# A change to a kernel

A Trainium2 kernel in Tile for eight cores. Each change is traced through the code before it is run; then its result is given, and at the end why.

## The inputs

From the reference program:

~~~python
kernel_name = 'mk_flamingo_gated_d1_seqx_r4_7c1413'
~~~

The reference program's inputs, by name, type and shape, before any split over the cores:

~~~text
x: bfloat16 [4, 512, 512]
ctx_2048: bfloat16 [4, 512, 512]
mask_Bx1xS2_ff0: bfloat16 [4, 1, 512]
g_xattn: bfloat16 [1]
g_ffn: bfloat16 [1]
L0_ffn_router: bfloat16 [512, 8]
L0_ffn_w_up_gate: bfloat16 [8, 512, 704]
L0_ffn_w_down: bfloat16 [8, 352, 512]
L0_ffn_shared_w_up_gate: bfloat16 [512, 2816]
L0_ffn_shared_w_down: bfloat16 [1408, 512]
~~~

## The kernel

This version passes the check below.

~~~python
import numpy as np
import ml_dtypes
import concourse.bass as bass
from concourse import mybir
from concourse.replica_groups import get_cc_xor_peer_info
BF = mybir.dt.bfloat16
F32 = mybir.dt.float32
ACT = mybir.ActivationFunctionType
OP = mybir.AluOpType
AX = mybir.AxisListType
GROUPS = [list(range(8))]
P = 128
D = 512
NE = 8
HID = 352
JS = 1408
CAP = 640
CT = 52
NCH = -(-P // CT)
PIECES = [(t, h, h + 256) for t in range(2) for h in (0, 256)]
EPS_LN = 1e-5
EPS_Q = 1e-12
FP8_MAX = 448.0
def input_shard_spec():
    return {
        "x": (("core_a", "core_b"), "hbm", None),
        "ctx_2048": (("core_a", "core_b"), None, None),
        "mask_Bx1xS2_ff0": (("core_a", "core_b"), None, None),
    }
def _consts(nc):
    c = np.zeros((P, 128 * 3 + NCH * CT), dtype=np.float32)
    c[:, 0:128] = np.eye(P)
    c[:, 128:256] = np.triu(np.ones((P, P)), 1)
    c[:, 256:384] = 1.0
    c[:, 384:] = np.arange(1, NCH * CT + 1)[None, :]
    cb = nc.inline_tensor(c.astype(ml_dtypes.bfloat16), name="const_bf")
    cf = nc.inline_tensor(np.eye(P, dtype=np.float32), name="const_f32")
    sel = np.zeros((8, 8, 128), dtype=np.float32)
    for p in range(8):
        sel[p, :p, :] = 1.0
    cs = nc.inline_tensor(sel.reshape(64, 128).astype(ml_dtypes.bfloat16), name="const_sel")
    return cb, cf, cs
def kernel(tc, ins, outs):
    nc = tc.nc
    V, S, G, T, Y = nc.vector, nc.scalar, nc.gpsimd, nc.tensor, nc.sync
    x_d = ins["x"].rearrange("b (t p) d -> p (b t) d", p=P)
    ctx_d = ins["ctx_2048"].rearrange("b (k p) d -> p (b k) d", p=P)
    bias_d = ins["mask_Bx1xS2_ff0"].rearrange("b o d -> (b o) d")
    router_d = ins["L0_ffn_router"].rearrange("(k p) e -> p k e", p=P)
    wug_d, wd_d = ins["L0_ffn_w_up_gate"], ins["L0_ffn_w_down"]
    swug_d, swd_d = ins["L0_ffn_shared_w_up_gate"], ins["L0_ffn_shared_w_down"]
    out_d = outs[0].rearrange("b s d -> (b s) d")
    cb_d, cf_d, cs_d = _consts(nc)
    def sync_dep(a, b):
        tc.add_manual_dep(
            a.ins, b.ins.name,
            mybir.DependencyInfo(mybir.DependencyClass.Sync, mybir.DependencyReason.DATA),
            reason="keep the DMA queue clear for the exchange")
    EP, EA, EV, EG = mybir.EngineType.PE, mybir.EngineType.Activation, mybir.EngineType.DVE, mybir.EngineType.Pool
    with tc.sbuf_pool(name="wts", bufs=1) as wp, tc.sbuf_pool(name="sb", bufs=1) as sb, \
            tc.sbuf_pool(name="rot", bufs=4) as rot, \
            tc.psum_pool(name="acc", bufs=1) as pacc, tc.psum_pool(name="mm", bufs=6) as pmm:
        def mm(name):
            return pmm.tile([P, 512], F32, name=name, tag="mm")
        def tl(name, shape, dt=F32, tag=None):
            return sb.tile(shape, dt, name=name, tag=tag or name)
        mxx, mxc, cnt = tl("mxx", [P, 1]), tl("mxc", [P, 1]), tl("cnt", [1, NE], BF)
        axx, axc, cnta = tl("axx", [P, 8, 1]), tl("axc", [P, 8, 1]), tl("cnta", [8, NE], BF)
        yo = tl("yo", [P, 2, D], BF)
        every = tl("every", [P, 7, 2, D], BF)
        with tc.collective(replica_groups=GROUPS, shared_outs=[axx[:], axc[:], cnta[:], every[:]], sems=3 + len(PIECES)) as cc, \
                tc.manual_schedule(engines={EP, EA, EV, EG}):
            sems = list(cc.sems)
            gx = tl("gx", [P, 2], BF)
            S.dma_start(out=gx[:, 0:1], in_=ins["g_xattn"][:].partition_broadcast(P))
            S.dma_start(out=gx[:, 1:2], in_=ins["g_ffn"][:].partition_broadcast(P))
            x = tl("x", [P, 2, D], BF)
            for t in range(2):
                Y.dma_start(out=x[:, t, :], in_=x_d[:, t, :])
            ca = tl("ca", [P, 2, 4, D], BF, "B")
            ctx, aC = ca[:, 0], ca[:, 1]
            for h in range(2):
                Y.dma_start(out=ctx[:, 2 * h:2 * h + 2, :], in_=ctx_d[:, 2 * h:2 * h + 2, :])
            idf = tl("idf", [P, P])
            Y.dma_start(out=idf[:], in_=cf_d[:])
            bias = tl("bias", [P, D], BF)
            Y.dma_start(out=bias[:], in_=bias_d.flatten().partition_broadcast(P))
            cb = tl("cb", [P, 384 + NCH * CT], BF)
            Y.dma_start(out=cb[:], in_=cb_d[:])
            idb, tri, ones, iota1 = cb[:, 0:128], cb[:, 128:256], cb[:, 256:384], cb[:, 384:384 + CT]
            router = tl("router", [P, 4, NE], BF)
            Y.dma_start(out=router[:], in_=router_d)
            swug = wp.tile([P, 4, 2 * JS], BF, name="swug")
            swd = wp.tile([P, 11, D], BF, name="swd")
            wug = wp.tile([P, 4, NE * 704 + 32], BF, name="wug")
            wd = wp.tile([P, NE, 3, D], BF, name="wd")
            swug_v = swug_d.rearrange("(k p) m -> p k m", p=P)
            V.memset(wug[:, :, NE * 704:], 0.0)
            def load_su(a, b):
                return [Y.dma_start(out=swug[:, :, a:b], in_=swug_v[:, :, a:b])]
            def load_e(e):
                return [
                    Y.dma_start(out=wug[:, :, e * 704:(e + 1) * 704], in_=wug_d[e].rearrange("(k p) m -> p k m", p=P)),
                    Y.dma_start(out=wd[:, e, 0:2, :], in_=wd_d[e, 0:256, :].rearrange("(k p) d -> p k d", p=P)),
                    Y.dma_start(out=wd[0:96, e, 2, :], in_=wd_d[e, 256:352, :]),
                ]
            load_su(0, 704)
            epsb = tl("epsb", [P, 1])
            V.memset(epsb[:], EPS_LN)
            onesf = tl("onesf", [P, P])
            V.memset(onesf[:], 1.0)
            S.preload_act_table(ACT.Sqrt)
            heb = [tl(f"he{i}", [P, 3, 2, 64], BF) for i in range(3)]
            Pw = tl("Pw", [P, 2, 4, 2, 64], BF)
            for h in heb:
                V.memset(h[:], 0.0)
            V.memset(Pw[:], 0.0)
            st, mv, rstd, xn = tl("st", [P, 2, 6]), tl("mv", [P, 2, 2]), tl("rstd", [P, 2]), tl("xn", [P, 2, D], F32, "A")
            pmx, dg = tl("pmx", [P, 2]), tl("dg", [P, 2, P])
            for t in range(2):
                V.bn_stats(st[:, t, :], x[:, t, :])
                V.bn_aggr(mv[:, t, :], st[:, t, :])
                S.activation(rstd[:, t:t + 1], mv[:, t, 1:2], ACT.Sqrt, bias=epsb[:])
            for t in range(2):
                V.reciprocal(rstd[:, t:t + 1], rstd[:, t:t + 1])
                V.tensor_scalar(xn[:, t, :], x[:, t, :], mv[:, t, 0:1], rstd[:, t:t + 1], op0=OP.subtract, op1=OP.mult)
            V.tensor_reduce(out=pmx[:, 0:1], in_=xn[:], axis=AX.XY, op=OP.max, apply_absolute_value=True)
            for h in range(2):
                S.activation(aC[:, 2 * h:2 * h + 2, :], ctx[:, 2 * h:2 * h + 2, :], ACT.Abs)
            def spread_a(w):
                V.tensor_scalar(dg[:, w, :], idf[:], pmx[:, w:w + 1], None, op0=OP.mult)
                p1 = mm(f"p1{w}")
                T.matmul(p1[:, 0:128], onesf[:], dg[:, w, :], start=True, stop=True)
                return p1
            def spread_b(p1, dst, out, sem):
                V.tensor_reduce(out=dst[:], in_=p1[:, 0:128], axis=AX.X, op=OP.max)
                inc = cc.remote_dma_broadcast_einops(out[:], dst[:], remote_sem=sem, repeat="R p f -> S p R f")
                trig = cc.last_trigger
                cc.wait_inc(sem, inc, acquire=[out[:]])
                return trig
            def warm(n):
                w = mm(f"warm{n}")
                for _ in range(n):
                    T.matmul(w[:], idb, aC[:, 0, :], start=True, stop=True)
            xnT = [mm("xnT0"), mm("xnT1")]
            for j in range(4):
                for t in range(2):
                    T.transpose(xnT[j // 2][:, (j % 2) * 256 + t * 128:(j % 2) * 256 + t * 128 + 128],
                                xn[:, t, j * 128:(j + 1) * 128], idf[:])
            aX = tl("aX", [P, 2, D], BF)
            for j in range(2):
                S.activation(aX[:, j, :], xnT[j][:], ACT.Abs)
            tg = tl("tg", [P, 2])
            S.preload_act_table(ACT.Silu)
            S.activation(tg[:], gx[:], ACT.Tanh)
            bg, xb = tl("bg", [P, D]), tl("xb", [P, 2, D])
            S.activation(bg[:], bias[:], ACT.Copy, scale=tg[:, 0:1])
            xq, cq = tl("xq", [P, 4, 256], BF), tl("cq", [P, 4, D], BF, "C")
            mX, mC = tl("mX", [P, 2, D], BF), tl("mC", [P, 4, D], BF)
            nidb = tl("nidb", [P, P], BF)
            p1x = spread_a(0)
            S.preload_act_table(ACT.Sqrt)
            f1, f2 = tl("f1", [P, 2, D], BF), tl("f2", [P, D], BF)
            V.tensor_tensor(f1[:], aC[:, 0:2, :], aC[:, 2:4, :], op=OP.max)
            V.tensor_tensor(f2[:], f1[:, 0, :], f1[:, 1, :], op=OP.max)
            trigx = spread_b(p1x, mxx, axx, sems[0])
            V.tensor_reduce(out=pmx[:, 1:2], in_=f2[:], axis=AX.X, op=OP.max)
            warm(3)
            p1c = spread_a(1)
            warm(5)
            rcs = tl("rcs", [P, NE])
            pr = mm("rcs")
            for k in range(4):
                T.matmul(pr[:, 0:NE], ones, router[:, k, :], start=(k == 0), stop=(k == 3))
            S.activation(rcs[:], pr[:, 0:NE], ACT.Copy)
            sc, sc20, iv, iv20, amx = (tl(n, [P, 2]) for n in ("sc", "sc20", "iv", "iv20", "amx"))
            def scales(w, src):
                o = slice(w, w + 1)
                V.tensor_reduce(out=amx[:, o], in_=src[:].rearrange("p r w -> p w r"), axis=AX.X, op=OP.max)
                V.tensor_scalar(iv20[:, o], amx[:, o], EPS_Q, 2.0 ** -20 / FP8_MAX, op0=OP.max, op1=OP.mult)
                V.tensor_scalar(iv[:, o], amx[:, o], EPS_Q, 1.0 / FP8_MAX, op0=OP.max, op1=OP.mult)
                V.reciprocal(sc20[:, o], iv20[:, o])
                V.reciprocal(sc[:, o], iv[:, o])
            def big(dst, ab, w):
                V.tensor_scalar(dst, ab, sc20[:, w:w + 1], 24576.0, op0=OP.mult, op1=OP.max)
            def shifted(src, m, w, name):
                tt = rot.tile([P, D], F32, name=name, tag="qt")
                V.scalar_tensor_tensor(tt[:], src, sc[:, w:w + 1], m, op0=OP.mult, op1=OP.add)
                return tt
            def back_pe(dst, tt, m, name):
                pq = mm(name)
                T.matmul(pq[:], nidb[:], m, start=True, stop=False)
                T.matmul(pq[:], idf[:], tt[:], start=False, stop=True)
                S.activation(dst, pq[:], ACT.Copy)
            scales(0, axx)
            V.tensor_scalar(nidb[:], idb, -1.0, None, op0=OP.mult)
            big(mX[:], aX[:], 0)
            trig1 = spread_b(p1c, mxc, axc, sems[1])
            for d in load_su(1408, 1792):
                sync_dep(d, trigx)
            loads = load_su(1792, 2112) + load_su(704, 1408) + load_su(2112, 2816)
            for e in range(NE):
                loads += load_e(e)
            loads.append(Y.dma_start(out=swd[:], in_=swd_d.rearrange("(k p) d -> p k d", p=P)))
            for d in loads:
                sync_dep(d, trig1)
            pid = nc.sync.partition_id()
            sel = tl("sel", [8, P], BF)
            Y.dma_start(out=sel[:], in_=cs_d[bass.ds(pid * 8, 8), :])
            G.tensor_tensor(xb[:, 0, :], x[:, 0, :], bg[:], op=OP.add)
            G.tensor_tensor(xb[:, 1, :], x[:, 1, :], bg[:], op=OP.add)
            pa = [pacc.tile([P, D], F32, name=f"xa{t}", tag=f"acc{t}") for t in range(2)]
            v3, t3 = tl("v3", [P, D]), tl("t3", [P, D])
            tx = [shifted(xnT[j][:], mX[:, j, :], 0, f"tx{j}") for j in range(2)]
            scales(1, axc)
            big(mC[:, 2:4, :], aC[:, 2:4, :], 1)
            S.activation(v3[:], ctx[:, 3, :], ACT.Copy, scale=sc[:, 1:2])
            for j in range(2):
                back_pe(xq[:, 2 * j:2 * j + 2, :].rearrange("p a b -> p (a b)"), tx[j], mX[:, j, :], f"qx{j}")
            G.tensor_tensor(t3[:], v3[:], mC[:, 3, :], op=OP.add)
            G.tensor_tensor(cq[:, 3, :], t3[:], mC[:, 3, :], op=OP.subtract)
            big(mC[:, 0:2, :], aC[:, 0:2, :], 1)
            tcs = [shifted(ctx[:, k, :], mC[:, k, :], 1, f"tc{k}") for k in range(3)]
            back_pe(cq[:, 0, :], tcs[0], mC[:, 0, :], "qc0")
            for k in (1, 2):
                V.tensor_tensor(cq[:, k, :], tcs[k][:], mC[:, k, :], op=OP.subtract)
            dq = tl("dq", [P, 1])
            V.scalar_tensor_tensor(dq[:], iv[:, 0:1], iv[:, 1:2], tg[:, 0:1], op0=OP.mult, op1=OP.mult)
            for t, k in [(t, k) for t in range(2) for k in (3, 0, 1, 2)]:
                T.matmul(pa[t][:], xq[:, k, t * 128:(t + 1) * 128], cq[:, k, :], start=(k == 3), stop=(k == 2))
            warm(3)
            x1, x1T = tl("x1", [P, 2, D]), tl("x1T", [P, 2, 2, D], BF, "A")
            st2, mv2, rstd2 = tl("st2", [P, 2, 6]), tl("mv2", [P, 2, 2]), tl("rstd2", [P, 2])
            xhi, xT = tl("xhi", [P, 2, D], BF), tl("xT", [P, 2, 4, 128], BF)
            def resid(t, a, b):
                V.scalar_tensor_tensor(x1[:, t, a:b], pa[t][:, a:b], dq[:], xb[:, t, a:b], op0=OP.mult, op1=OP.add)
            def ln2_s(t):
                V.bn_stats(st2[:, t, :], x1[:, t, :])
                V.bn_aggr(mv2[:, t, :], st2[:, t, :])
                S.activation(rstd2[:, t:t + 1], mv2[:, t, 1:2], ACT.Sqrt, bias=epsb[:])
            def norm(dst, t, a, b):
                V.tensor_scalar(dst[:, t, a:b], x1[:, t, a:b], mv2[:, t, 0:1], rstd2[:, t:t + 1], op0=OP.subtract, op1=OP.mult)
            def tr(src, dst, t, nm, a, b, on_act):
                pt = pmm.tile([P, b - a, 128], BF, name=f"pt{nm}{t}{a}", tag="mm")
                for j in range(a, b):
                    T.transpose(pt[:, j - a, :], src[:, t, j * 128:(j + 1) * 128], idb)
                if on_act:
                    S.activation(dst[:, t, a:b, :], pt[:], ACT.Copy)
                else:
                    V.tensor_copy(dst[:, t, a:b, :], pt[:])
            def tr32(t):
                pt = mm(f"x1T{t}")
                for j in range(4):
                    T.transpose(pt[:, j * 128:(j + 1) * 128], x1[:, t, j * 128:(j + 1) * 128], idf[:])
                S.activation(x1T[:, t, 0, :], pt[:], ACT.Copy)
                return pt
            resid(0, 0, D)
            ln2_s(0)
            resid(1, 0, 256)
            px = [tr32(0)]
            warm(3)
            V.reciprocal(rstd2[:, 0:1], rstd2[:, 0:1])
            norm(xhi, 0, 0, 256)
            norm(xhi, 0, 256, 512)
            tr(xhi, xT, 0, "h", 0, 2, True)
            resid(1, 256, 512)
            tr(xhi, xT, 0, "h", 2, 4, False)
            warm(1)
            ln2_s(1)
            S.preload_act_table(ACT.Silu)
            V.reciprocal(rstd2[:, 1:2], rstd2[:, 1:2])
            norm(xhi, 1, 0, D)
            def tr_low(t):
                V.tensor_tensor(x1T[:, t, 1, :], px[t][:], x1T[:, t, 0, :], op=OP.subtract)
            tr_low(0)
            hs = tl("hs", [P, 11, 256], BF)
            def su(t, m0):
                n = min(2, 11 - m0)
                pu = mm(f"su{t}{m0}")
                for i in range(n):
                    for gu in range(2):
                        o = pu[:, (gu * 2 + i) * 128:(gu * 2 + i) * 128 + 128]
                        c0 = gu * JS + (m0 + i) * 128
                        for k in range(4):
                            T.matmul(o, swug[:, k, c0:c0 + 128], xT[:, t, k, :], start=(k == 0), stop=(k == 3))
                sg = rot.tile([P, 256], BF, name=f"sg{t}{m0}", tag="sg")
                S.activation(sg[:, 0:n * 128], pu[:, 0:n * 128], ACT.Silu)
                V.tensor_tensor(hs[:, m0:m0 + n, t * 128:(t + 1) * 128],
                                sg[:, 0:n * 128].rearrange("p (a b) -> p a b", b=128),
                                pu[:, 256:256 + n * 128].rearrange("p (a b) -> p a b", b=128), op=OP.mult)
            lg, m8, i8f, w2 = tl("lg", [P, 2, NE]), tl("m8", [P, 2, 8]), tl("i8f", [P, 2, 2]), tl("w2", [P, 2, 2])
            i8 = tl("i8", [P, 2, 8], mybir.dt.uint32)
            M, M0, M1 = tl("M", [P, 2, NE], BF), tl("M0", [P, 2, NE]), tl("M1", [P, 2, NE])
            Wc, io8 = tl("Wc", [P, 2, NE]), tl("io8", [P, NE])
            def route_pe(t):
                pl = mm(f"lg{t}")
                for k in range(8):
                    T.matmul(pl[:, 0:NE], x1T[:, t, k // 4, (k % 4) * 128:(k % 4) * 128 + 128], router[:, k % 4, :],
                             start=(k == 0), stop=(k == 7))
                return pl
            def route_top(pl):
                for t in range(2):
                    V.tensor_scalar(M0[:, t, :], rcs[:], mv2[:, t, 0:1], None, op0=OP.mult)
                for t in range(2):
                    V.tensor_tensor(lg[:, t, :], pl[t][:, 0:NE], M0[:, t, :], op=OP.subtract)
                for t in range(2):
                    V.max(m8[:, t, :], lg[:, t, :])
                for t in range(2):
                    V.max_index(i8[:, t, :], m8[:, t, :], lg[:, t, :])
                V.tensor_tensor(w2[:, :, 0], m8[:, :, 0], m8[:, :, 1], op=OP.subtract)
                V.tensor_copy(i8f[:], i8[:, :, 0:2])
                V.tensor_tensor(w2[:, :, 1], w2[:, :, 0], rstd2[:], op=OP.mult)
                for t in range(2):
                    V.tensor_scalar(M0[:, t, :], io8[:], i8f[:, t, 0:1], None, op0=OP.is_equal)
                    V.tensor_scalar(M1[:, t, :], io8[:], i8f[:, t, 1:2], None, op0=OP.is_equal)
                V.tensor_tensor(M[:], M0[:], M1[:], op=OP.add)
                S.activation(w2[:, :, 1], w2[:, :, 1], ACT.Tanh, scale=0.5)
            w3, Mw, lpg, Wv = tl("w3", [P, 2, 2]), tl("Mw", [P, 2, NE]), tl("lpg", [P, 2, NE]), tl("Wv", [P, 2, NE])
            def route_w():
                for i, f in enumerate((0.5, -0.5)):
                    V.tensor_scalar(w3[:, :, i], w2[:, :, 1], f, 0.5, op0=OP.mult, op1=OP.add)
                for t in range(2):
                    V.tensor_scalar(Mw[:, t, :], M0[:, t, :], w3[:, t, 0:1], None, op0=OP.mult)
                for t in range(2):
                    V.scalar_tensor_tensor(Wc[:, t, :], M1[:, t, :], w3[:, t, 1:2], Mw[:, t, :], op0=OP.mult, op1=OP.add)
            def capacity():
                pb = mm("pb")
                T.matmul(pb[:, 0:NE], sel[:], cnta[:], start=True, stop=True)
                T.matmul(pb[:, NE:2 * NE], sel[:], cnta[:], start=True, stop=False)
                T.matmul(pb[:, NE:2 * NE], ones, M[:, 0, :], start=False, stop=True)
                V.tensor_tensor(lpg[:], lp[:], pb[:, 0:2 * NE].rearrange("p (a b) -> p a b", a=2), op=OP.add)
                V.scalar_tensor_tensor(Wv[:], lpg[:], float(CAP), Wc[:], op0=OP.is_lt, op1=OP.mult)
            def slots(dst, iota, t):
                V.tensor_tensor(dst[:, t, :, :], iota.unsqueeze(1).to_broadcast([P, NE, CT]),
                                lm[:, t, :].unsqueeze(2).to_broadcast([P, NE, CT]), op=OP.is_equal)
            V.tensor_scalar(io8[:], iota1[:, 0:NE], -1.0, None, op0=OP.add)
            su(0, 0)
            px.append(tr32(1))
            su(0, 2)
            tr_low(1)
            su(0, 4)
            pl = [route_pe(0), route_pe(1)]
            route_top(pl)
            tr(xhi, xT, 1, "h", 0, 4, False)
            su(0, 6)
            su(0, 8)
            pc = mm("pc")
            for t in range(2):
                T.matmul(pc[0:1, t * NE:(t + 1) * NE], ones[:, 0:1], M[:, t, :], start=True, stop=True)
            cn2, nmx, nmi = tl("cn2", [1, 2, NE]), tl("nmx", [1, 1]), tl("nmi", [1, 1], mybir.dt.int32)
            V.tensor_copy(cn2[:], pc[0:1, 0:2 * NE].rearrange("p (a b) -> p a b", a=2))
            V.tensor_tensor(cnt[:], cn2[:, 0, :], cn2[:, 1, :], op=OP.add)
            inc = cc.remote_dma_broadcast_einops(cnta[:], cnt[:], remote_sem=sems[2], repeat="R p f -> S (R p) f")
            cc.wait_inc(sems[2], inc, acquire=[cnta[:]])
            lp, lm, lmf = tl("lp", [P, 2, NE]), tl("lm", [P, 2, NE], BF), tl("lmf", [P, 2, NE])
            Pm = tl("Pm", [P, 2, NE, CT], BF)
            pp = mm("pp")
            for t in range(2):
                T.matmul(pp[:, t * NE:(t + 1) * NE], tri, M[:, t, :], start=True, stop=True)
            V.tensor_copy(lp[:], pp[:, 0:2 * NE].rearrange("p (a b) -> p a b", a=2))
            V.tensor_reduce(out=nmx[:], in_=cn2[:], axis=AX.XY, op=OP.max)
            V.scalar_tensor_tensor(lm[:], lp[:], 1.0, M[:], op0=OP.add, op1=OP.mult)
            V.tensor_copy(nmi[:], nmx[:])
            V.tensor_copy(lmf[:], lm[:])
            for t in range(2):
                slots(Pm, iota1, t)
                su(0, 10) if t == 0 else su(1, 0)
            most = nc.values_load(nmi[:], min_val=0, max_val=P,
                                  skip_runtime_bounds_check_because="a count of one tile's 128 tokens")
            XeT = tl("XeT", [P, 4, 4, 4, CT], BF)
            oe, Sc = tl("oe", [P, 2, 4, D], BF, "B"), tl("Sc", [P, 2, 4, 128], BF, "C")
            def gather(pm):
                for j in range(4):
                    for t in range(2):
                        pg = mm(f"pg{j}{t}")
                        T.matmul(pg[:, 0:NE * CT], xhi[:, t, j * 128:(j + 1) * 128], pm[:, t, :, :].rearrange("p a b -> p (a b)"),
                                 start=True, stop=True)
                        dst = XeT[:, j, :, 1:3, :] if t else XeT[:, j, :, 0:4:3, :]
                        src = pg[:, 0:NE * CT].rearrange("p (a b c) -> p a b c", a=4, b=2)
                        if t:
                            V.tensor_copy(dst, src)
                        else:
                            S.activation(dst, src, ACT.Copy)
            def up(e):
                pgt, put = mm(f"eg{e}"), mm(f"eu{e}")
                n = 2 * CT
                rhs = [XeT[:, k, e // 2, 2 * (e % 2):2 * (e % 2) + 2, :].rearrange("p a b -> p (a b)") for k in range(4)]
                for gu, pt in ((0, pgt), (1, put)):
                    for m in range(3):
                        c0 = e * 704 + gu * HID + m * 128
                        for k in range(4):
                            T.matmul(pt[:, m * n:(m + 1) * n], wug[:, k, c0:c0 + 128], rhs[k], start=(k == 0), stop=(k == 3))
                sg = rot.tile([P, 3 * n], BF, name=f"esg{e}", tag="esg")
                S.activation(sg[:], pgt[:, 0:3 * n], ACT.Silu)
                he = heb[e % 3]
                V.tensor_tensor(he[:, :, :, 0:CT], sg[:].rearrange("p (a b c) -> p a b c", a=3, b=2),
                                put[:, 0:3 * n].rearrange("p (a b c) -> p a b c", a=3, b=2), op=OP.mult)
            def down(e):
                po = mm(f"po{e}")
                for m in range(3):
                    kp = P if m < 2 else 96
                    T.matmul(po[:], heb[e % 3][0:kp, m, :, :].rearrange("p a b -> p (a b)"), wd[0:kp, e, m, :],
                             start=(m == 0), stop=(m == 2))
                S.activation(oe[0:64, e % 2, e // 2, :], po[0:64, :], ACT.Copy)
                V.tensor_copy(oe[64:128, 1 - e % 2, e // 2, :], po[64:128, :])
            def combine_w(pm, t):
                for q in range(2):
                    V.tensor_tensor(Pw[:, t, :, q ^ t, 0:CT], pm[:, t, q::2, :], Wv[:, t, q::2].unsqueeze(2).to_broadcast([P, 4, CT]), op=OP.mult)
            def combine_t(t):
                pt = pmm.tile([P, 4, 128], BF, name=f"ps{t}", tag="mm")
                for e in range(4):
                    T.transpose(pt[:, e, :], Pw[:, t, e, :, :].rearrange("p a b -> p (a b)"), idb)
                V.tensor_copy(Sc[:, t, :, :], pt[:])
            with tc.If(most > CT):
                route_w()
                capacity()
                io2, pm2 = tl("io2", [P, CT], BF), tl("pm2", [P, 2, CT], BF)
                pw2, sc2 = tl("pw2", [P, 2, 2, 64], BF), tl("sc2", [P, 2, 128], BF)
                xe2, oe2 = tl("xe2", [P, 4, 2, CT], BF), tl("oe2", [P, D], BF)
                V.memset(pw2[:], 0.0)
                he, n = heb[0], 2 * CT
                with tc.For_i(CT, NCH * CT, CT) as c:
                    with tc.For_i(0, NE) as e:
                        V.tensor_copy(io2[:], cb[:, bass.ds(384 + c, CT)])
                        for t in range(2):
                            V.tensor_scalar(pm2[:, t, :], io2[:], lmf[:, t, bass.ds(e, 1)], None, op0=OP.is_equal)
                            V.tensor_scalar(pw2[:, t, t, 0:CT], pm2[:, t, :], Wv[:, t, bass.ds(e, 1)], None, op0=OP.mult)
                        pg, ps = mm(f"xg"), pmm.tile([P, 2, 128], BF, name=f"xs", tag="mm")
                        for j in range(4):
                            for t in range(2):
                                T.matmul(pg[:, j * n + t * CT:j * n + (t + 1) * CT], xhi[:, t, j * 128:(j + 1) * 128], pm2[:, t, :],
                                         start=True, stop=True)
                        V.tensor_copy(xe2[:].rearrange("p a b c -> p (a b c)"), pg[:, 0:4 * n])
                        pgt, put = mm(f"xa"), mm(f"xb")
                        for gu, pt in ((0, pgt), (1, put)):
                            for m in range(3):
                                for k in range(4):
                                    T.matmul(pt[:, m * n:(m + 1) * n], wug[:, k, bass.ds(e * 704 + (gu * HID + m * 128), 128)],
                                             xe2[:, k, :, :].rearrange("p a b -> p (a b)"), start=(k == 0), stop=(k == 3))
                        sg = rot.tile([P, 3 * n], BF, name=f"xc", tag="esg")
                        S.activation(sg[:], pgt[:, 0:3 * n], ACT.Silu)
                        V.tensor_tensor(he[:, :, :, 0:CT], sg[:].rearrange("p (a b c) -> p a b c", a=3, b=2),
                                        put[:, 0:3 * n].rearrange("p (a b c) -> p a b c", a=3, b=2), op=OP.mult)
                        po = mm(f"xd")
                        for m in range(3):
                            kp = P if m < 2 else 96
                            T.matmul(po[:], he[0:kp, m, :, :].rearrange("p a b -> p (a b)"),
                                     wd[0:kp, bass.ds(e, 1), m, :].rearrange("p a b -> p (a b)"), start=(m == 0), stop=(m == 2))
                        S.activation(oe2[:], po[:], ACT.Copy)
                        for t in range(2):
                            T.transpose(ps[:, t, :], pw2[:, t, :, :].rearrange("p a b -> p (a b)"), idb)
                        V.tensor_copy(sc2[:], ps[:])
                        for t in range(2):
                            pe = mm(f"xe{t}")
                            T.matmul(pe[:], sc2[:, t, :], oe2[:], start=True, stop=True)
                            V.scalar_tensor_tensor(x1[:, t, :], pe[:], tg[:, 1:2], x1[:, t, :], op0=OP.mult, op1=OP.add)
            for m0 in (2, 4, 6):
                su(1, m0)
            gather(Pm)
            su(1, 8)
            su(1, 10)
            up(0)
            for e in range(1, NE + 1):
                if e < NE:
                    up(e)
                down(e - 1)
                if e == 2:
                    route_w()
                elif e == 3:
                    capacity()
                    combine_w(Pm, 0)
                elif e == 4:
                    combine_w(Pm, 1)
                elif e == 5:
                    combine_t(0)
                elif e == 6:
                    combine_t(1)
            for i, (t, a, b) in enumerate(PIECES):
                acc = pacc.tile([P, 512], F32, name=f"fin{i}", tag=f"acc{i % 2}")[:, 0:b - a]
                for m in range(11):
                    T.matmul(acc, hs[:, m, t * 128:(t + 1) * 128], swd[:, m, a:b], start=(m == 0), stop=False)
                for e in range(4):
                    T.matmul(acc, Sc[:, t, e, :], oe[:, t, e, a:b], start=False, stop=(e == 3))
                V.scalar_tensor_tensor(yo[:, t, a:b], acc, tg[:, 1:2], x1[:, t, a:b], op0=OP.mult, op1=OP.add)
            own = out_d[0:256, :].rearrange("(t p) d -> p t d", t=2)
            oth = out_d[256:2048, :].rearrange("(r t p) d -> p r t d", r=7, t=2)
            for arm in tc.SwitchCoreId([mybir.EngineType.Pool, mybir.EngineType.SP], n=256):
                r = arm.logical % 8
                if r:
                    pr = get_cc_xor_peer_info(arm.logical, r, node_id_4=arm.node_id_4)
                    for i, (t, a, b) in enumerate(PIECES):
                        cc.remote_dma(every[:, r - 1, t, a:b], yo[:, t, a:b], remote_sem=sems[3 + i], pid=pr.peer_pid,
                                      routing_id=pr.peer_routing_id, dma_engine_mask=pr.peer_dma_mask)
                else:
                    tot = 0
                    cc.wait_entry_barrier(synchronizes=[every[:]])
                    for k in range(1, 8):
                        pr = get_cc_xor_peer_info(arm.logical ^ k, k, node_id_4=arm.node_id_4)
                        tot += bin(pr.peer_dma_mask).count("1")
                    for i, (t, a, b) in enumerate(PIECES):
                        cc.wait_inc(sems[3 + i], tot, acquire=[every[:, :, t, a:b]])
                        Y.dma_start(out=own[:, t, a:b], in_=yo[:, t, a:b])
                        Y.dma_start(out=oth[:, :, t, a:b], in_=every[:, :, t, a:b])
~~~

## The check

Each version is built for the chip and then run in the instruction-level simulator with its race detector on. The run must end, and the outputs must be finite and agree with the reference within bounds. A version can fail by a data race, a semaphore race, a deadlock, NaN or inf, wrong values, a read of memory that it has not written, or a refusal by the build. The simulator fills memory that was never written with NaN and refuses most reads of bytes that still belong to an earlier tile. Tile gives a tile its slot at its first write; tiles of one tag take their slots in the order in which the code first writes them, while other ready work may be reordered; a deadlock over slots is found when the kernel is built. The race detector takes semaphore waits and drains, with what follows from them, as order. Queue order serves between TensorE's matmuls and transposes, except in the row-tile case below; on another engine it does not order a compute instruction's write after an earlier compute instruction's read, whatever the distance. It also counts as data races, when nothing orders them, two engines on one PSUM bank and 32-partition quadrant, reads included; two matmuls from different row tiles of one tiling mode into one bank and quadrant; and two Pool instructions in which different Q7 cores both read or both write the same 16 partitions, the cores being counted from each operand's start partition. A wait on an engine's compute instruction covers its earlier compute instructions. Most reads of SBUF or PSUM bytes last written under another tensor's name are refused, padding included.

## Change 1, to the kernel above

~~~diff
--- before.py
+++ after.py
@@ -274,7 +274,7 @@
                 V.tensor_tensor(x1T[:, t, 1, :], px[t][:], x1T[:, t, 0, :], op=OP.subtract)
             tr_low(0)
             hs = tl("hs", [P, 11, 256], BF)
-            def su(t, m0):
+            def su_pe(t, m0):
                 n = min(2, 11 - m0)
                 pu = mm(f"su{t}{m0}")
                 for i in range(n):
@@ -283,11 +283,16 @@
                         c0 = gu * JS + (m0 + i) * 128
                         for k in range(4):
                             T.matmul(o, swug[:, k, c0:c0 + 128], xT[:, t, k, :], start=(k == 0), stop=(k == 3))
+                return pu
+            def su_act(t, m0, pu):
+                n = min(2, 11 - m0)
                 sg = rot.tile([P, 256], BF, name=f"sg{t}{m0}", tag="sg")
                 S.activation(sg[:, 0:n * 128], pu[:, 0:n * 128], ACT.Silu)
                 V.tensor_tensor(hs[:, m0:m0 + n, t * 128:(t + 1) * 128],
                                 sg[:, 0:n * 128].rearrange("p (a b) -> p a b", b=128),
                                 pu[:, 256:256 + n * 128].rearrange("p (a b) -> p a b", b=128), op=OP.mult)
+            def su(t, m0):
+                su_act(t, m0, su_pe(t, m0))
             lg, m8, i8f, w2 = tl("lg", [P, 2, NE]), tl("m8", [P, 2, 8]), tl("i8f", [P, 2, 2]), tl("w2", [P, 2, 2])
             i8 = tl("i8", [P, 2, 8], mybir.dt.uint32)
             M, M0, M1 = tl("M", [P, 2, NE], BF), tl("M0", [P, 2, NE]), tl("M1", [P, 2, NE])
@@ -357,14 +362,14 @@
             pp = mm("pp")
             for t in range(2):
                 T.matmul(pp[:, t * NE:(t + 1) * NE], tri, M[:, t, :], start=True, stop=True)
+            V.tensor_reduce(out=nmx[:], in_=cn2[:], axis=AX.XY, op=OP.max)
             V.tensor_copy(lp[:], pp[:, 0:2 * NE].rearrange("p (a b) -> p a b", a=2))
-            V.tensor_reduce(out=nmx[:], in_=cn2[:], axis=AX.XY, op=OP.max)
+            V.tensor_copy(nmi[:], nmx[:])
             V.scalar_tensor_tensor(lm[:], lp[:], 1.0, M[:], op0=OP.add, op1=OP.mult)
-            V.tensor_copy(nmi[:], nmx[:])
             V.tensor_copy(lmf[:], lm[:])
-            for t in range(2):
-                slots(Pm, iota1, t)
-                su(0, 10) if t == 0 else su(1, 0)
+            su(0, 10)
+            su(1, 0)
+            pus = [su_pe(1, m0) for m0 in (2, 4)]
             most = nc.values_load(nmi[:], min_val=0, max_val=P,
                                   skip_runtime_bounds_check_because="a count of one tile's 128 tokens")
             XeT = tl("XeT", [P, 4, 4, 4, CT], BF)
@@ -454,8 +459,11 @@
                             pe = mm(f"xe{t}")
                             T.matmul(pe[:], sc2[:, t, :], oe2[:], start=True, stop=True)
                             V.scalar_tensor_tensor(x1[:, t, :], pe[:], tg[:, 1:2], x1[:, t, :], op0=OP.mult, op1=OP.add)
-            for m0 in (2, 4, 6):
-                su(1, m0)
+            slots(Pm, iota1, 0)
+            su_act(1, 2, pus[0])
+            slots(Pm, iota1, 1)
+            su_act(1, 4, pus[1])
+            su(1, 6)
             gather(Pm)
             su(1, 8)
             su(1, 10)
~~~

### Trace

1. Hunks in the diff's order.
   - Hunk 1 renames `su` to `su_pe`. It allocates `pu` (tag "mm", one bank) and runs the matmuls.
   - Hunk 2 adds `return pu`, `su_act` (Silu into `sg`, product into `hs`) and a wrapper `su`.
   - Hunk 3 moves the `nmx` reduce ahead of the `lp` copy and the `nmi` copy ahead of `lm`. It removes both `slots(Pm, ...)`, keeps `su(0, 10)` and `su(1, 0)`, and adds `pus = [su_pe(1, m0) for m0 in (2, 4)]` before `values_load`.
   - Hunk 4, after the `tc.If`, issues `slots` for t=0, `su_act(1, 2, ...)`, `slots` for t=1, `su_act(1, 4, ...)` and `su(1, 6)`.

2. Split of `su`. Does the pair compute what the old body did? `n = min(2, 11 - m0)` stands in both halves. For m0=2 and m0=4, n=2; for m0=10, n=1. At n=1, `su_pe` writes columns 0:128 (gate, gu=0) and 256:384 (up, gu=1). `su_act` reads `pu[:, 0:128]` and `pu[:, 256:384]`, both written. At n=2, all 512 columns are written by gu*2+i = 0..3. The same columns are read as before, so no unwritten PSUM is read.

3. Accumulation inside one bank. Each of the four 128-column groups has `start=(k == 0)`, `stop=(k == 3)`, and a group finishes before the next one starts. The Trainium skill's PSUM page says `first_mm` clears the bits and not the data, so the finished columns keep their sums. Nothing else may write that bank while `pu` is live, because each "mm" tile is a full 2 KiB bank: 6 for "mm" plus 2 for acc0 and acc1 make 8. The sums therefore survive until `su_act` as long as the slot is not handed out again.

4. Operands of the early `su_pe(1, 2)` and `su_pe(1, 4)`. `xT[:, 1]` is written by `tr(xhi, xT, 1, "h", 0, 4, False)`, issued before `su(0, 6)`. The `swug` columns are 256:768 for the gate and 1664:2176 for the up half. The loads 0:704, 704:1408, 1408:1792, 1792:2112 and 2112:2816 cover them and are issued far earlier. Every byte has its writer, under its own name.

5. `nmx` and `nmi`. `cn2` is copied from `pc` before the collective send, and `nmx` reduces over it. `V.tensor_copy(nmi[:], nmx[:])` now has the `lp` copy in front of it. Could it read a stale `nmx`? Tile records the read-after-write and sets the semaphore. `values_load` still comes after the `nmi` copy in the code, and `lm` needs `lp`, which is copied earlier. Values are unchanged.

6. `Pm` moved behind the `If`. Who reads `Pm`? `gather(Pm)` and `combine_w(Pm, t)`, both after the new place. Inside the `If` the code uses `pm2`, `lmf`, `Wv`, `xhi` and `x1`, never `Pm`. `lmf` is still written before the branch. `lm` and `iota1`, which the late `slots` reads, are not rewritten in the branch. `Pm` has its own tag, so no other tile waits for it.

7. PSUM slots across the branch are the real question: `pus[0]` and `pus[1]` are released only by the `V.tensor_tensor` after the `If`, so two of six slots stay taken through the whole branch. First writes up to the branch run `pc`, `pp`, `su010`, `su10`, `su12`, `su14`. The readers of `pc` (`cn2`), `pp` (`lp`), `su010` and `su10` all stand before the branch, so four slots are free or will become so without anything after it.

8. Run the branch with four slots. `capacity()` takes `pb`; `lpg` reads it, and it is done.
   - In the loop body the first writes go `xg`, `xa`, `xb`, `xd`, `xs`, `xe0`, `xe1`. The tile `ps` is created beside `xg` but its first write is the transpose after `xd`.
   - `xg` is freed by the copy to `xe2`, which precedes the matmuls of `xa`. `xa` and `xb` are freed by Silu and by the product into `he`, which precede `xd`.
   - `xd` is freed by the copy to `oe2`, `xs` by `sc2`. `xe0` and `xe1` are freed by the updates of `x1`.
   - Even when every reader lags, at most about three tiles are live at once, and each reader depends only on earlier body work. The first trip (c=52, e=0), a middle one (c=52, e=4) and the last (c=104, e=7) have the same list. Four slots are enough.

9. Would a slot be taken by strict rotation, so that `xd` must have the slot of `su12`? `pb`, `xg`, `xa`, `xb` would use the other four, and `xd` would then wait for a release behind the branch, a cycle. Tile assigns a slot from the free pool at the first write, so a held slot is passed over. This closes on that rule; it is the place where most risk remains.

10. Dependency across the control flow. TensorE writes `pus` before the `If`; ScalarE and VectorE read after it. `xhi` already crosses the branch from VectorE to TensorE's `gather`. The loop back edges drain the engines before semaphores are reset, so on the taken path the matmuls are complete; on the other path the recorded wait stands. ScalarE reads `pu[:, 0:256]` first, and VectorE's product needs `sg`, so the two do not meet on the bank.

11. After the branch. VectorE runs slots 0, product 2, slots 1, product 4, product 6. ScalarE runs Silu 2, 4, 6. TensorE runs `su_pe(1, 6)`, then the eight `pg` tiles of `gather`. `su16` finds one of four free slots. `gather` for t=0 needs `Pm[:, 0]` and t=1 needs `Pm[:, 1]`; both precede the `XeT` copies on VectorE, and nothing before them waits on `gather`. "sg" has four buffers, each freed by its own product. No cycle appears. `hs` receives m0 = 0,2,4,6,8,10 for both t, so it is complete before the `fin` matmuls.

12. Weighing. Indices, values and writers come out unchanged, and SBUF does not grow. The riskiest new access is the pair of PSUM tiles held over the dynamic branch; the body's own releases, such as `V.tensor_copy(xe2[:]...` before the matmuls of `xa`, let it live on four slots. The forecast is a pass, with a slot deadlock at the build as the leading alternative.

Verdict before the run: it passes the check (chance of passing: 83 in 100).

### Result

The version deadlocked.

~~~text
concourse.bass_interp.DeadlockException: Deadlock detected!
Tile pb_647 (needed by I-640, BassTileConditionalBlock from kernel.py::419) is waiting for a slot of tag 'mm' of pool 'mm' (bufs=6); only 2 of that tag's slots are held (by su12_596, su14_613), but this control-flow block can't start until as many are free as its body uses.
If the tiles on a line above must be live at the same time, raise bufs= for their tag or give some of them another tag.
Core 0, ins I-743, InstTensorTensor from kernel.py::339 deadlocked waiting for instruction I-640, BassTileConditionalBlock from kernel.py::419 to start in instruction I-743
Core 0, ins I-745, InstActivation from kernel.py::290 deadlocked waiting for instruction I-640, BassTileConditionalBlock from kernel.py::419 to start in instruction I-745
Core 0, ins I-746, InstTensorTensor from kernel.py::291 deadlocked waiting for instruction I-745, InstActivation from kernel.py::290 to complete in instruction I-746
Core 0, ins I-746, InstTensorTensor from kernel.py::291 deadlocked waiting for instruction I-743, InstTensorTensor from kernel.py::339 to start in instruction I-746
Core 0, ins I-747, InstTensorTensor from kernel.py::339 deadlocked waiting for instruction I-746, InstTensorTensor from kernel.py::291 to start in instruction I-747
Core 0, ins I-749, InstActivation from kernel.py::290 deadlocked waiting for instruction I-745, InstActivation from kernel.py::290 to start in instruction I-749
Core 0, ins I-750, InstTensorTensor from kernel.py::291 deadlocked waiting for instruction I-749, InstActivation from kernel.py::290 to complete in instruction I-750
Core 0, ins I-750, InstTensorTensor from kernel.py::291 deadlocked waiting for instruction I-747, InstTensorTensor from kernel.py::339 to start in instruction I-750
Core 0, ins I-752, InstMatmult from kernel.py::285 deadlocked waiting for instruction I-648, InstMatmult from kernel.py::333 to start in instruction I-752
[cut]
~~~

## Trying a fix

The message says that the conditional block cannot start until tag `mm` has as many free slots as its body uses; `pb` is the tile named. `su12` and `su14` hold two of six. The call `pus = [su_pe(1, m0) for m0 in (2, 4)]` fills them before `tc.If(most > CT)`, and `su_act` reads them only behind it. I-745 waits for block I-640 to start, while I-640 waits for slots whose release needs I-745 and I-746: a cycle. Steps 8 and 9 counted live tiles in the body; the block instead needs its slots free at entry, and four are too few. The body writes eight `mm` tiles. A repair must keep both sums outside `mm`. Tags `acc0` and `acc1` are idle between `resid` and `fin0`, `fin1`, and all eight banks are already assigned, so raising `bufs` is no way out. The message is cut after I-752.

~~~diff
--- before.py
+++ after.py
@@ -275,7 +275,8 @@
             tr_low(0)
             hs = tl("hs", [P, 11, 256], BF)
-            def su_pe(t, m0):
+            def su_pe(t, m0, pu=None):
                 n = min(2, 11 - m0)
-                pu = mm(f"su{t}{m0}")
+                if pu is None:
+                    pu = mm(f"su{t}{m0}")
                 for i in range(n):
                     for gu in range(2):
@@ -370,5 +371,5 @@
             su(0, 10)
             su(1, 0)
-            pus = [su_pe(1, m0) for m0 in (2, 4)]
+            pus = [su_pe(1, m0, pacc.tile([P, D], F32, name=f"su1{m0}", tag=f"acc{i}")) for i, m0 in enumerate((2, 4))]
             most = nc.values_load(nmi[:], min_val=0, max_val=P,
                                   skip_runtime_bounds_check_because="a count of one tile's 128 tokens")
~~~

No `mm` tile is then held across the branch: the readers of `pc`, `pp`, `su010` and `su10` all precede it. `acc0` passes from `xa0` to `su12` to `fin0`, `acc1` from `xa1` to `su14` to `fin1`, each freed by earlier readers, and the body uses neither tag. PSUM stays at eight banks and each tile fills one. The remaining risk is a fault hidden behind the deadlock, in the PSUM reads across the block; a pass is likely. Chance of passing: 90 in 100.

The patched version passed the check.

The run confirms that nothing else failed once `su12` and `su14` left tag `mm`; it was not run on a chip. The patch cures the fault for the check and keeps the change whole, but `acc0` and `acc1` are now held across the branch. "A repair must keep both sums outside `mm`" is false: body tiles could take other tags instead. "Steps 8 and 9 counted live tiles" holds of step 8 only; step 9 argued about slot assignment.

## Why change 1 failed

The deciding rule comes from the message: a control-flow block starts only when its tag has as many free slots as the block's body uses. The message does not give the size of that need. Four free slots did not suffice, so the need exceeds four; likely it is all six. Before the change every earlier "mm" tile had its readers ahead of the `If`, so all six slots could come free.

On a chip. The build stops while the instructions are being ordered, so no program exists and nothing reaches a chip.

The trace in hindsight. Step 7 named the right pair and the right release point. Step 8 then went wrong: "Four slots are enough." It took the peak of live tiles, about three, as if the body's instructions drew slots one by one. Step 9 relied on "a held slot is passed over" without asking what a control-flow block demands before it starts. Step 11's "No cycle appears" is false for the same reason, and so is step 12's claim that the body's own releases let the pair live on four slots, though step 12 did name a slot deadlock at the build as the leading alternative.

The printed code shows eight "mm" tiles in the body against six slots, two of them held for readers behind the block. An `If` is scheduled as one discrete unit, and the message shows the readers behind it waiting for it to start, so they cannot free a slot while it waits. That called for the conservative count of the body's tiles. The patched version leaves the body's demand as it was and passes because nothing holds an "mm" slot across the block.

To carry over. When a change keeps a pool tile live across a `tc.If`, with its reader after the block, count the tiles of that tag inside the block, up to `bufs` at most (the kernel before the change passes with eight on six slots), against the slots left. The block needs its slots free before it starts, so do not rely on reuse within its body to lower the demand to the peak live count. A tag that the body does not use can hold the tile instead, if it is idle there.
